# A change to a kernel

A Trainium2 kernel in raw Bass. Each change is traced through the code before it is run; then its result is given, and at the end why.

## The inputs

From the reference program:

~~~python
kernel_name = 'mk_decoder_postln_d2_seqx_r4_48f079'
~~~

The reference program's inputs, by name, type and shape:

~~~text
x: float32 [8, 256, 512]
ctx_1024: float32 [8, 256, 256]
fside_BxSx2_0: float32 [8, 256, 2]
mask_BxS2_bf1: bool [8, 256]
L0_attn_Wqkv: float32 [512, 16, 96]
L0_attn_bqkv: float32 [16, 96]
L0_attn_Wout: float32 [16, 32, 512]
L0_attn_bout: float32 [512]
L0_xattn_Wq: float32 [512, 2048]
L0_xattn_Wk: float32 [256, 1024]
L0_xattn_Wv: float32 [256, 1024]
L0_xattn_Wo: float32 [2048, 512]
L0_ffn_w1: float32 [1365, 512]
L0_ffn_w3: float32 [1365, 512]
L0_ffn_w2: float32 [512, 1365]
L1_attn_Wqa: float32 [512, 384]
L1_attn_Wqb: float32 [384, 2048]
L1_attn_Wkva: float32 [512, 192]
L1_attn_Wkvb: float32 [128, 3072]
L1_attn_Wo: float32 [2048, 512]
L1_xattn_Wq: float32 [512, 512]
L1_xattn_Wkv: float32 [256, 1024]
L1_xattn_Wout: float32 [512, 512]
L1_xattn_bout: float32 [512]
L1_ffn_w1: float32 [2048, 512]
L1_ffn_b1: float32 [2048]
L1_ffn_w2: float32 [512, 2048]
L1_ffn_b2: float32 [512]
~~~

## The kernel

This version passes the check below. Parts that the changes do not touch are left out, as marked.

~~~python
from contextlib import ExitStack
import numpy as np
import concourse.bass as bass
from concourse import mybir
ALU = mybir.AluOpType
ACT = mybir.ActivationFunctionType
AX_X = mybir.AxisListType.X
F32 = mybir.dt.float32
F32R = mybir.dt.float32r
BF16 = mybir.dt.bfloat16
I32 = mybir.dt.int32
P = 128
B, S, D = 8, 256, 512
QT = S // P
DK = D // P
# ... lines 16 to 22 left out
    def round(self, i, before=0):
# ... lines 24 to 48 left out
FIRST_STEPS = 5
NEWTON_STEPS = 10
LN_STEPS = 3 + NEWTON_STEPS + 1
def row_statistics(core, step, e, r, w, n=QT):
# ... lines 53 to 76 left out
def normalise_rows(core, step, e, r, out, w, n=QT):
# ... lines 78 to 80 left out
class Turns:
# ... lines 82 to 92 left out
    def bank(self, b, use):
        return self.numbers[b if isinstance(b, int) else 1, use] % 2
def has(b, whose):
    return not isinstance(b, int) or {"prev": b > 0, "here": b < B, "next": b < B - 1}[whose]
# ... lines 97 to 109 left out
class Room:
# ... lines 111 to 114 left out
    def ps(self, name, shape, dt=F32):
        return self.ctx.enter_context(self.nc.psum_tensor(f"{self.name}_{name}_ps", shape, dt))
# ... lines 117 to 122 left out
def opening_stage(core, wv, wo, bv, bo, x_in, xwq, xwk, xwv, xwo, ctx_T, mask_rows, kept, landing, load_ahead):
    nc = core.nc
    SH, SD = 16, 32
    H, KV, HD, CK = 16, 8, 128, 2
    QUARTERS, PER = 4, 4
# ... lines 128 to 130 left out
    PR = 3
    PARTS = 10
    FIRST, LAST = -9, HEADS + 12
    with ExitStack() as ctx:
# ... lines 135 to 143 left out
        kT = m.sb("kT", [P, 2, 2, 2, S], F32R)
# ... lines 145 to 147 left out
        nmax = m.sb("nmax", [P, PR, QT])
        p = m.sb("p", [P, PR, QT, S])
        den = m.sb("den", [P, PR, QT])
        pT = m.sb("pT", [P, 2, 2, QT, S], F32R)
# ... lines 152 to 162 left out
        a_ps = m.ps("a", [P, 2, 512])
        q_ps = m.ps("q", [P, 512])
        s_ps = m.ps("s", [P, 2, 512])
# ... lines 166 to 177 left out
        a_full, a_hi, a_out = m.sem("a_full"), m.sem("a_hi"), m.sem("a_out")
        q_full, q_hi, q_out = m.sem("q_full"), m.sem("q_hi"), m.sem("q_out")
        s_full, s_out, exped = m.sem("s_full"), m.sem("s_out"), m.sem("exped")
# ... lines 181 to 204 left out
        for g in range(QUARTERS):
            for c in range(PARTS):
                first = (-4, -4, -3, -3, -2, -2, 1, 2, 3, 4)[c] if g == 0 else PER * B * g + (-3 if c < 2 else -2 if c < 6 else 5)
                parts[first].append((g, c))
        def part(of, c):
# ... lines 210 to 218 left out
        def _(sp):
# ... lines 220 to 244 left out
            sp.wait_ge(a_full, a_at["sum", 0, 0] + 1)
# ... lines 246 to 267 left out
        def _(pool):
# ... lines 269 to 274 left out
            def add_bias(b):
                if b == 0:
                    pool.wait_ge(s0_full, 3 * 16)
                pool.wait_ge(a_full, a_at["x0", b, QT - 1] + 1)
                xb = core.x[:, b * QT:(b + 1) * QT, :]
                pool.tensor_tensor(xb, xb, bo_sb[:, :].unsqueeze(1).broadcast_to([P, QT, D]), ALU.add).then_inc(bo_in, 1)
            def split_context(u):
                pool.wait_ge(c_full, (u + 1) * 16)
                if u >= 2:
                    pool.wait_ge(a_full, a_at["v", u - 2, 0] + 1)
# ... lines 285 to 304 left out
        def _(pe):
            def a_bank(use):
                n = a_at[use]
                if n >= 2:
                    before = order[n - 2]
                    if before in out_at:
                        pe.wait_ge(a_out, out_at[before] + 1)
# ... lines 312 to 314 left out
            def summed_rows(use):
# ... lines 316 to 320 left out
                mm.then_inc(a_full, 1)
            def x_over(use, b, q):
# ... lines 323 to 329 left out
                mm.then_inc(a_full, 1)
            def first_values(use, b):
# ... lines 332 to 337 left out
                mm.then_inc(a_full, 1)
            def first_output(use, b, q):
                pe.wait_ge(a_hi, hi_at["v0", b, 0] + 1)
                pe.matmul(a_bank(use), vT[:, q * P:(q + 1) * P], wo_sum[:, :], start=True, stop=True).then_inc(a_full, 1)
            def keys(use, u):
# ... lines 343 to 352 left out
                mm.then_inc(a_full, 1)
            def values(use, u):
# ... lines 355 to 364 left out
                mm.then_inc(a_full, 1)
            def probabilities_over(use, h):
# ... lines 367 to 371 left out
                mm.then_inc(a_full, 1)
# ... lines 373 to 387 left out
            def scores(h):
                u = h // PER
                if h % PER == 0:
                    pe.wait_ge(a_out, out_at["k", u, 0] + 1)
                if h % 2 == 0:
                    pe.wait_ge(q_out, h // 2 + 1)
                if h >= 2:
                    pe.wait_ge(s_out, (h - 1) * QT)
                for q in range(QT):
                    for n, (of, by) in enumerate(PASSES):
                        mm = pe.matmul(s_ps[:, h % 2, q * S:(q + 1) * S], qT[:, of, h % 4, q * P:(q + 1) * P],
                                       kT[:, u % 2, by, h % PER // 2, :], start=(n == 0), stop=(n == 2))
                mm.then_inc(s_full, 1)
            def outputs(h):
                u, j = h // PER, h % PER // 2
                pe.wait_ge(a_out, out_at["p", h, 0] + 1)
                if h % PER == 0:
                    pe.wait_ge(a_out, out_at["v", u, 0] + 1)
# ... lines 406 to 456 left out
        def _(act):
            def high(use):
                kind, n, q = use
                at = a_at[use]
                act.wait_ge(a_full, at + 1)
                t = a_ps[:, at % 2, :]
                if kind == "p":
                    act.copy(pT[:, n % 2, 0, :, :], t.rearrange("p (k n) -> p k n", k=QT)).then_inc(a_hi, 1)
                elif kind == "k":
                    if n >= 2:
                        act.wait_ge(s_full, (n - 1) * PER)
                    act.copy(kT[:, n % 2, 0, :, :], t.rearrange("p (j n) -> p j n", j=2)).then_inc(a_hi, 1)
# ... lines 469 to 472 left out
                elif kind == "v0":
                    if n == 0:
                        act.wait_ge(summed, 3)
                    else:
                        act.wait_ge(a_full, a_at["y0", n - 1, QT - 1] + 1)
                    act.activation(vT[:, :], t[:, 0:S], ACT.Identity, bias=bv_sum[:, :]).then_inc(a_hi, 1)
                elif kind == "x0":
                    if n and q == 0:
                        act.wait_ge(a_full, a_at["v0", n - 1, 0] + 1)
# ... lines 482 to 495 left out
            for i in steps:
# ... lines 497 to 499 left out
                if 1 <= i <= HEADS:
                    h = i - 1
                    for q in range(QT):
                        act.wait_ge(s_out, h * QT + q + 1)
# ... lines 504 to 509 left out
                if i % 2 and 4 <= i < HEADS + 4:
                    pair = (i - 4) // 2
                    act.wait_ge(o_full, pair + 1)
# ... lines 513 to 516 left out
                for g, c in parts[i]:
                    if c == 0:
                        act.wait_ge(raw_kv, (g + 1) * 32)
                        if g:
                            act.wait_ge(a_full, a_at["v", g * B - 1, 0] + 1)
# ... lines 522 to 529 left out
                    act.copy(part(wh, c), part(landing, c)).then_inc(w_hi, 1)
        @block.vector
        def _(dve):
            norm = Steps(dve, norm_steps, LN_STEPS)
            first = Steps(dve, norm_steps, FIRST_STEPS)
            def low(use):
# ... lines 536 to 540 left out
                else:
                    dve.wait_ge(a_full, at + 1)
                if kind == "p":
                    of, to = t.rearrange("p (k n) -> p k n", k=QT), pT[:, n % 2, :, :, :]
                elif kind == "k":
                    of, to = t.rearrange("p (j n) -> p j n", j=2), kT[:, n % 2, :, :, :]
                elif kind == "v":
                    of, to = t.rearrange("p (k n) -> p k n", k=QT), v[:, n % 2, :, :, :]
                if kind in ("p", "k", "v"):
                    dve.tensor_tensor(to[:, 1], of, to[:, 0].bitcast(F32), ALU.subtract).then_inc(a_out, 1)
                elif kind == "y0":
# ... lines 552 to 554 left out
                    dve.tensor_tensor(xq, t, xq, ALU.add).then_inc(a_out, 1)
                else:
                    dve.tensor_copy(wo_sum[:, :], t).then_inc(a_out, 1)
# ... lines 558 to 586 left out
            for i in steps:
                if 1 <= i <= HEADS:
                    h = i - 1
                    dve.wait_ge(s_full, h + 1)
                    if h >= 2:
                        dve.wait_ge(exped, (h - 1) * QT)
                    for q in range(QT):
                        dve.tensor_tensor_reduce(ms[:, h % 2, q, :], s_ps[:, h % 2, q * S:(q + 1) * S], bias[:, h // PER % B, :],
                                                 -SCALE, 3.0e38, ALU.add, ALU.min, nmax[:, h % PR, q:q + 1]).then_inc(s_out, 1)
# ... lines 596 to 612 left out
                if i % 2 and 4 <= i < HEADS + 4:
                    pair = (i - 4) // 2
                    two = slice(2 * pair % 4, 2 * pair % 4 + 2)
                    dve.wait_ge(o_hi, pair + 1)
# ... lines 617 to 630 left out
                for b in range(B):
                    if i == PER * b - 7:
                        dve.wait_ge(a_out, out_at["y0", b, QT - 1] + 1)
# ... lines 634 to 654 left out
                for g, c in parts[i]:
                    dve.wait_ge(w_hi, g * PARTS + c + 1)
                    dve.tensor_tensor(part(wl, c), part(landing, c), part(wh, c).bitcast(F32), ALU.subtract).then_inc(w_lo, 1)
def ternary_ffn_stage(core, w1, w3, w2, count, raw, w1_full, ahead, ahead_behind):
    nc = core.nc
    FT = w1.shape[2] // P
    N = FT * DK
    RING = 3
    with ExitStack() as ctx:
# ... lines 664 to 667 left out
        MC = 4 * P
        junk = m.sb("junk", [P, MC], BF16)
        part = m.sb("part", [P, 3, N * P // MC])
# ... lines 671 to 682 left out
        a_ps = m.ps("a", [P, 2, 512])
# ... lines 684 to 690 left out
        a_full, a_hi, a_out = m.sem("a_full"), m.sem("a_hi"), m.sem("a_out")
# ... lines 692 to 697 left out
        def _(sp):
            for n, (to, of, _) in list(enumerate(flat))[1:]:
                if n == 2:
                    sp.wait_ge(tern, 1)
                sp.dma_start(to[:, :].rearrange("p (k n) -> p k n", k=of.shape[1]), of).then_inc(raw_full[n], 16)
# ... lines 703 to 714 left out
        def _(pe):
# ... lines 716 to 719 left out
            def x_over(b):
                pe.wait_ge(xs_full, b + 1)
                for q in range(QT):
                    pe.wait_ge(a_out, b * QT + q + 1)
                    for k in range(DK):
                        mm = pe.transpose(a_ps[:, q, k * P:(k + 1) * P], xs[:, q, k * P:(k + 1) * P], core.ident[:, :])
                    mm.then_inc(a_full, 1)
            def round_of(b, more):
                pe.wait_ge(a_out, b * QT + QT + QT)
# ... lines 729 to 758 left out
        def _(act):
# ... lines 760 to 767 left out
            def x_high(b):
                for q in range(QT):
                    act.wait_ge(a_full, b * QT + q + 1)
                    act.copy(xh[:, :, q * P:(q + 1) * P],
                             a_ps[:, q, :].rearrange("p (k n) -> p k n", k=DK)).then_inc(a_hi, 1)
# ... lines 773 to 785 left out
        def _(dve):
            dve.sem_inc(a_out, QT)
            dve.sem_inc(h_out, 1)
            dve.sem_inc(y_out, QT)
            for n, (of, _, to) in enumerate(flat):
                dve.wait_ge(raw_full[n], 16)
                dve.wait_ge(absed, (n + 1) * (N * P // MC))
                dve.tensor_reduce(mag[:, n:n + 1], part[:, n, :], AX_X, ALU.add).then_inc(mag_ready, 1)
# ... lines 794 to 806 left out
            def x_low(b):
                for q in range(QT):
                    dve.wait_ge(a_hi, b * QT + q + 1)
                    dve.tensor_tensor(xl[:, :, q * P:(q + 1) * P], a_ps[:, q, :].rearrange("p (k n) -> p k n", k=DK),
                                      xh[:, :, q * P:(q + 1) * P].bitcast(F32), ALU.subtract).then_inc(a_out, 1)
# ... lines 812 to 843 left out
def latent_attention_stage(core, weights, rope_cos, rope_sin):
    nc = core.nc
    H, HD, NOPE, PE_D, LORA = 16, 128, 64, 64, 128
    QL = weights["wqa"].tile.shape[2] // P
    PAIRS = H // 2
    HC = 4
    SCALE = 1.0 / float(np.sqrt(HD))
    PR = 4
# ... lines 852 to 856 left out
    with ExitStack() as ctx:
# ... lines 858 to 869 left out
        kT = m.sb("kT", [P, 4, S])
        c = m.sb("c", [P, QT, LORA])
        nmax = m.sb("nmax", [P, PR, QT])
# ... lines 873 to 879 left out
        def in_place(n, spec, **sizes):
            first = taken[0]
# ... lines 882 to 885 left out
        pT = in_place(2 * QT * S, "t q s", t=2, q=QT)
# ... lines 887 to 890 left out
        a_ps = m.ps("a", [P, 2, 512])
        s_ps = m.ps("s", [P, 2, 512])
# ... lines 893 to 897 left out
        a_full, a_out = m.sem("a_full"), m.sem("a_out")
        s_full, s_out = m.sem("s_full"), m.sem("s_out")
# ... lines 900 to 946 left out
        def _(pe):
            def a_bank(at):
                pe.wait_ge(a_out, at[0] + 1)
                return a_ps[:, at[1], :]
            def s_bank(at):
                pe.wait_ge(s_out, at[0] + 1)
                return s_ps[:, at[1], :]
            def x_over(b, at, q):
# ... lines 955 to 958 left out
                mm.then_inc(a_full, 1)
            def latents(at, x_at, j):
                if j == 0:
                    pe.wait_ge(a_out, x_at + 3)
# ... lines 963 to 968 left out
                mm.then_inc(a_full, 1)
            def latent_rows(at, q):
# ... lines 971 to 974 left out
                mm.then_inc(s_full, 1)
            def query_rows(at, l_at, chunk, q):
                if l_at is not None:
                    pe.wait_ge(a_out, l_at + 3)
# ... lines 979 to 982 left out
                mm.then_inc(s_full, 1)
            def pair_queries(b, at, j):
                if j % 2 == 0:
                    use = ("here", "rows", j // 2, QT - 1)
                    last = s_turns.at(b, use) if j else rows0_at(b)
                    pe.wait_ge(s_out, last + 3)
# ... lines 989 to 993 left out
                mm.then_inc(a_full, 1)
            def pair_keys(b, j):
                pe.wait_ge(k_out, b * PAIRS + j + 1)
                pe.matmul(k_ps[:, :], wkb_sb[:, 0, 2 * j * NOPE:2 * (j + 1) * NOPE], lT[:, QL, :],
                          start=True, stop=True).then_inc(k_full, 1)
            def pair_over(b, j):
                pair_queries(b, a_turn(b, ("here", "qT", j)), j)
                pair_keys(b, j)
            def rotated_over(b, at, q):
                if q == 0:
                    pe.wait_ge(s_out, c_at(b) + 3)
                pe.transpose(a_bank(at)[:, 0:P], pe2[:, q, :, :], core.ident[:, :]).then_inc(a_full, 1)
            def scores(b, h):
                if h % 2 == 0:
                    pe.wait_ge(a_out, a_turns.at(b, ("here", "qT", h // 2)) + 3)
                    pe.wait_ge(k_out, b * PAIRS + 1 + h // 2 + 1)
                t = s_bank(s_turn(b, ("here", "s", h, 0)))
                for q in range(QT):
                    mm = pe.matmul(t[:, q * S:q * S + (q + 1) * P], qT[:, h % 4, q * P:(q + 1) * P],
                                   kT[:, h % 4, 0:(q + 1) * P], start=True, stop=True)
                mm.then_inc(s_full, 1)
            def probabilities_over(b, h):
                pe.wait_ge(p_full, b * H + h + 1)
                t = a_bank(a_turn(b, ("here", "pT", h))).rearrange("p (k n) -> p k n", k=QT)
# ... lines 1018 to 1021 left out
                mm.then_inc(a_full, 1)
            def outputs(b, h):
                pe.wait_ge(a_out, a_turns.at(b, ("here", "pT", h)) + 3)
                if h % 2 == 0:
                    pe.wait_ge(o_out, b * PAIRS + h // 2 + 1)
                at = (h % 2) * S
                pe.matmul(o_ps[:, at:at + S], c[:, 0, :], pT[:, h % 2, 0, :], start=True, stop=False)
                mm = pe.matmul(o_ps[:, at + P:at + S], c[:, 1, :], pT[:, h % 2, 1, P:S], start=False, stop=True)
                if h % 2:
                    mm.then_inc(o_full, 1)
            def project(b, h):
                if h % 2 == 0:
                    pe.wait_ge(o_out, b * PAIRS + 1 + h // 2 + 1)
# ... lines 1035 to 1042 left out
            def round_of(b):
                for q in range(QT):
                    rotated_over(b, a_turn(b, ("here", "pe", q)), q)
                pair_over(b, 0)
                for i in range(STEPS):
                    if 1 <= i <= H:
                        scores(b, i - 1)
                    for use in s_turns.steps[i]:
                        if use[1] == "rows" and use[0] == "here":
# ... lines 1052 to 1056 left out
                    if i % 2 and (i + 1) // 2 < PAIRS:
                        pair_over(b, (i + 1) // 2)
                    if has(b, "next"):
# ... lines 1060 to 1064 left out
                        for use in s_turns.steps[i]:
                            if use[0:2] == ("next", "rows"):
# ... lines 1067 to 1074 left out
            for h in range(H):
                pe.matmul(a_bank((h, h % 2)), wvbT_sb[:, 0, h * P:(h + 1) * P], wo_sb[:, h, :],
                          start=True, stop=True).then_inc(a_full, 1)
# ... lines 1078 to 1091 left out
        def _(act):
            def bank(at):
                act.wait_ge(a_full, at[0] + 1)
                return a_ps[:, at[1], :]
            def take(at, of, n):
                t = bank(at)
                if of == "x":
                    act.copy(xT[:, :, n * P:(n + 1) * P], t.rearrange("p (k n) -> p k n", k=DK)).then_inc(a_out, 1)
                    if n == QT - 1:
                        act.sem_inc(xs_free, 1)
                elif of == "l":
                    act.copy(lT[:, n:n + 2, :], t.rearrange("p (j n) -> p j n", j=2)).then_inc(a_out, 1)
                elif of == "pe":
                    for h in range(4):
                        rows = slice(PE_D, P) if h % 2 == 0 else slice(0, PE_D)
                        cp = act.copy(kT[rows, h, n * P:(n + 1) * P], t[rows, 0:P])
                    cp.then_inc(a_out, 1)
                elif of == "qT":
                    h = 2 * n % 4
                    act.copy(qT[:, h:h + 2, :], t.rearrange("p (h n) -> p h n", h=2)).then_inc(a_out, 1)
                elif of == "pT":
                    act.copy(pT[:, n % 2, 0, :], t[:, 0:S])
                    act.copy(pT[:, n % 2, 1, P:S], t[:, S + P:2 * S]).then_inc(a_out, 1)
            def exponentials(b, h):
                act.wait_ge(s_out, s_turns.at(b, ("here", "s", h, 0)) + 3)
                for q in range(QT):
                    act.activation(p[:, h % PR, q, 0:(q + 1) * P], ms[:, h % 2, q, 0:(q + 1) * P], ACT.Exp,
                                   scale=-1.0, bias=nmax[:, h % PR, q:q + 1],
                                   accum_out=den[:, h % PR, q:q + 1]).then_inc(exped, 1)
            def pair_keys(b, j):
                act.wait_ge(k_full, b * PAIRS + j + 1)
                h = 2 * j % 4
                act.copy(kT[0:NOPE, h, :], k_ps[0:NOPE, :])
                act.copy(kT[NOPE:P, h + 1, :], k_ps[NOPE:P, :]).then_inc(k_out, 1)
            def outputs_high(b, pair):
                act.wait_ge(o_full, b * PAIRS + pair + 1)
                h = 2 * pair % 4
                act.copy(oh[:, h:h + 2, :], o_ps[:, :].rearrange("p (h n) -> p h n", h=2)).then_inc(o_hi, 1)
            def round_of(b):
                for i in range(-1, STEPS):
# ... lines 1132 to 1135 left out
                    for use in a_turns.steps[i]:
                        if has(b, use[0]):
# ... lines 1138 to 1140 left out
            act.sem_inc(a_out, 2)
            act.sem_inc(k_out, 1)
            act.sem_inc(xs_free, 1)
            for h in range(H):
                act.copy(woh[:, h, :], bank((h, h % 2))).then_inc(w_hi, 1)
            act.wait_ge(a_out, 2 + H)
# ... lines 1147 to 1154 left out
        def _(dve):
            dve.sem_inc(s_out, 2)
# ... lines 1157 to 1164 left out
            def products(of, n, q):
                co = cos[:, q, :].unsqueeze(1).broadcast_to([P, n, half])
                si = sin[:, q, :].unsqueeze(1).broadcast_to([P, n, half])
                dve.tensor_tensor(rt[:, q, 0:n, 0:half], of[:, :, 0::2], co, ALU.mult)
                dve.tensor_tensor(rt[:, q, 0:n, half:], of[:, :, 1::2], co, ALU.mult)
                dve.tensor_tensor(ru[:, q, 0:n, 0:half], of[:, :, 1::2], si, ALU.mult)
                rope.done(dve.tensor_tensor(ru[:, q, 0:n, half:], of[:, :, 0::2], si, ALU.mult))
            def sums(to, heads, q):
                dve.tensor_tensor(to[:, :, 0::2], rt[:, q, heads, 0:half], ru[:, q, heads, 0:half], ALU.subtract)
                return dve.tensor_tensor(to[:, :, 1::2], rt[:, q, heads, half:], ru[:, q, heads, half:], ALU.add)
            def latent_rows(at, q):
                dve.wait_ge(s_full, at[0] + 1)
                t = s_ps[:, at[1], :]
                dve.tensor_copy(c[:, q, :], t[:, 0:LORA])
                products(t[:, LORA:LORA + PE_D].unsqueeze(1), 1, q)
                rope.done(sums(pe2[:, q, 0:1, :], slice(0, 1), q))
                dve.tensor_copy(pe2[:, q, 1, :], pe2[:, q, 0, :]).then_inc(s_out, 1)
            def query_rows(at, chunk, q):
                dve.wait_ge(s_full, at[0] + 1)
                t = s_ps[:, at[1], :].rearrange("p (h d) -> p h d", h=HC)
                to = rows_q[:, q, chunk % 2 * HC:(chunk % 2 + 1) * HC, :]
                dve.tensor_copy(to[:, 0::2, 0:NOPE], t[:, 0::2, 0:NOPE])
                dve.tensor_copy(to[:, 1::2, PE_D:HD], t[:, 1::2, 0:NOPE])
                products(t[:, :, NOPE:HD], HC, q)
                sums(to[:, 0::2, NOPE:HD], slice(0, HC, 2), q)
                sums(to[:, 1::2, 0:PE_D], slice(1, HC, 2), q).then_inc(s_out, 1)
            def take_scores(b, at, h):
                dve.wait_ge(s_full, at[0] + 1)
# ... lines 1193 to 1195 left out
                for q in range(QT):
                    n = (q + 1) * P
                    last = dve.tensor_tensor_reduce(ms[:, h % 2, q, 0:n], s_ps[:, at[1], q * S:q * S + n],
                                                    bias[:, S - n:S], -SCALE, 3.0e38, ALU.add, ALU.min,
                                                    nmax[:, h % PR, q:q + 1])
                last.then_inc(s_out, 1)
            def finish(b, part):
                if part == 0:
# ... lines 1204 to 1208 left out
                else:
                    normalise_part(core, norm, dve, part - 1, r, lambda q: core.x[:, b * QT + q, :], w)
            def round_of(b):
                step.round(b)
                rope.round(b, ROPE_BEFORE)
                for i in range(STEPS):
# ... lines 1215 to 1226 left out
                    if has(b, "prev") and i in END_AT:
                        finish(b - 1, END_AT.index(i))
                    for use in s_turns.steps[i]:
                        if has(b, use[0]) and use[1] == "rows":
                            query_rows(s_turn(b, use), *use[2:])
                        if has(b, use[0]) and use[1] == "c":
                            latent_rows(s_turn(b, use), use[3])
                    if i >= 5 and i % 2 and i - 5 < H:
                        h = i - 5
                        dve.wait_ge(o_hi, b * PAIRS + h // 2 + 1)
                        dve.tensor_tensor(ol[:, h % 4:h % 4 + 2, :], o_ps[:, :].rearrange("p (h n) -> p h n", h=2),
                                          oh[:, h % 4:h % 4 + 2, :].bitcast(F32), ALU.subtract).then_inc(o_out, 1)
                if has(b, "next"):
                    rope.end()
                step.end()
            for h in range(H):
                dve.wait_ge(w_hi, h + 1)
                dve.tensor_tensor(wol[:, h, :], a_ps[:, h % 2, :], woh[:, h, :].bitcast(F32), ALU.subtract).then_inc(a_out, 1)
# ... lines 1245 to 1255 left out
def axial_attention_stage(core, wq, wk, wv, wo, bo, ctx_T, places):
    nc = core.nc
    H, HD, CK = 32, 16, 2
    XD = 4 * HD
    GH = 8
    G = H // GH
    PAIRS = GH // 2
    F = HD // 2
    FREQS = [float(np.float32(10000.0) ** np.float32(-j / 4)) for j in range(4)]
    QSCALE = 1.0 / float(np.sqrt(HD))
    TWO_PI = 2 * np.pi
    C1 = 6.28125
    C2 = float(np.float32(TWO_PI - C1))
    PI_BELOW = 3.1415925
    LAG = GH + 4
    PV_LAG = LAG + GH + 2
    OUT_LAG = PV_LAG + 1
    Q_AT, K_AT, V_AT, Y_AT = (8, 11), (19, 21), (15, 16), (18, 20)
    XT_AT = (3, 4)
    LN_AT = (24, 26, 28)
    def head_of(n):
        return n // GH, n % GH // 2, n % 2
    with ExitStack() as ctx:
        m = Room(nc, ctx, "s4")
        wq_sb = m.sb("wq", [P, DK, D])
        wk_sb = m.sb("wk", [P, CK, D])
        wv_sb = m.sb("wv", [P, CK, D])
# ... lines 1283 to 1297 left out
        qx = m.sb("qx", [P, G, QT, GH, XD], F32R)
        kx = m.sb("kx", [P, G, QT, GH, XD], F32R)
        qTx = m.sb("qTx", [P, 2, PAIRS, S], F32R)
        qTm = m.sb("qTm", [P, 2, PAIRS, S], F32R)
        kT = m.sb("kT", [P, H // 2, S], F32R)
        v = m.sb("v", [P, QT, H, 2 * HD])
        one = m.sb("one", [P, 2, 2 * HD])
        nmax = m.sb("nmax", [P, 2, QT, GH])
        pT = m.sb("pT", [P, 2 * GH, QT, S])
        rden = m.sb("rden", [P, S])
        oT = m.sb("oT", [P, G, S])
        r = m.sb("r", [P, QT, D])
        w = m.norm_tiles()
        t_ps = m.ps("t", [P, 2, 512])
        f_ps = m.ps("f", [P, 512])
        a_ps = m.ps("a", [P, 2, 512])
        s_ps = m.ps("s", [P, 2, 512])
        o_ps = m.ps("o", [P, 2, S])
        w_full, pos_full, c_full, c_free = m.sem("w_full"), m.sem("pos_full"), m.sem("c_full"), m.sem("c_free")
        table, angles, sines, fixed = m.sem("table"), m.sem("angles"), m.sem("sines"), m.sem("fixed")
        xs_full, xs_free = m.sem("xs_full"), m.sem("xs_free")
        t_full, t_out, f_full, f_out = m.sem("t_full"), m.sem("t_out"), m.sem("f_full"), m.sem("f_out")
        rot_full, x_full, x_free, x_steps = m.sem("rot_full"), m.sem("x_full"), m.sem("x_free"), m.sem("x_steps")
        a_full, a_out, max_full = m.sem("a_full"), m.sem("a_out"), m.sem("max_full")
        s_full, s_out, pv_done = m.sem("s_full"), m.sem("s_out"), m.sem("pv_done")
        o_out = m.sem("o_out")
        dve_steps, high_in, rden_in = m.sem("dve_steps"), m.sem("high_in"), m.sem("rden_in")
        block = ctx.enter_context(nc.Block())
        uses = {n: [] for n in range(H)}
        for g in range(G):
            for q in range(QT):
                n = GH * (g + 1) + 1 + q
                uses[n % H].append(("here" if n < H else "prev", "m", g, q))
                whose = "here" if g + 1 < G else "next"
                uses[GH * g + 3 + q].append((whose, "k", (g + 1) % G, q))
                uses[GH * g + 5 + q].append((whose, "q", (g + 1) % G, q))
# ... lines 1334 to 1337 left out
        for whose, of, at in (("next", "q", Q_AT), ("next", "k", K_AT), ("here", "v", V_AT), ("prev", "y", Y_AT)):
            for q, n in enumerate(at):
                uses[n].append((whose, of, q))
        f_turns = Turns(2 * QT, uses)
        shift = {"prev": -1, "here": 0, "next": 1}
        @block.sync
        def _(sp):
            sp.dma_start(pos[...], places).then_inc(pos_full, 16)
            for to, of in ((wq_sb, wq), (wk_sb, wk), (wv_sb, wv), (bo_sb, bo), (wo_sb, wo)):
                sp.dma_start(to[...], of).then_inc(w_full, 16)
# ... lines 1348 to 1351 left out
        def _(pool):
# ... lines 1353 to 1360 left out
            for e in range(2):
                for part in range(2):
                    pool.memset(one[:, e, part * HD:(part + 1) * HD], 1.0 if e == part else 0.0)
            pool.wait_ge(fixed, 1)
            n = G * QT * GH
            for rows in (qx, kx):
                rows = rows[:, :, :, :, :].rearrange("p s q h d -> p (s q h) d")
                cp = pool.tensor_copy(rows[:, :, 3 * HD + 2:XD], blank[:, 0:HD - 2].unsqueeze(1).broadcast_to([P, n, HD - 2]))
            pool.tensor_copy(rows[:, :, 3 * HD:3 * HD + 2],
                             core.ones[:, 0:2 * n].rearrange("p (n t) -> p n t", t=2)).then_inc(fixed, 1)
            step = Steps(pool, x_steps, G)
            def split(b):
                step.round(b)
                for g in range(G):
# ... lines 1375 to 1378 left out
                    heads = slice(GH * g, GH * (g + 1))
                    pool.tensor_copy(qx[:, g, :, :, 3 * HD:3 * HD + 2].rearrange("p q h d -> p (q h) d"),
                                     blank[:, 0:2].unsqueeze(1).broadcast_to([P, QT * GH, 2]))
                    for q in range(QT):
                        for which, to in enumerate((qx, kx)):
                            to = to[:, g, q, :, :].rearrange("p h (c d) -> p h c d", c=4)
                            both = rot[:, which, q, heads, :].unsqueeze(2).broadcast_to([P, GH, 2, HD])
                            high = to[:, :, 0:2, :] if which == 0 else to[:, :, 0:3:2, :]
                            cp = pool.tensor_copy(high, both)
                    step.done(cp)
                    for q in range(QT):
                        for which, to in enumerate((qx, kx)):
                            to = to[:, g, q, :, :].rearrange("p h (c d) -> p h c d", c=4)
                            low = to[:, :, 2 - which, :]
                            cp = pool.tensor_tensor(low, rot[:, which, q, heads, :], to[:, :, 0, :].bitcast(F32),
                                                    ALU.subtract)
                    cp.then_inc(x_full, 1)
                    if g == 1 and has(b, "next"):
                        rows_of(b + 1)
                step.end()
            split(0)
            for b in range(1, B - 1):
                split(b)
            split(B - 1)
        @block.tensor
        def _(pe):
            def rows_over(b, at, bank, of, g, q):
                if of == "x":
                    pe.wait_ge(xs_full, b + 1)
                elif of == "m":
                    pe.wait_ge(max_full, b * G + g + 1)
                else:
                    pe.wait_ge(x_full, b * G + g + 1)
                pe.wait_ge(t_out, at + 1)
                for k in range(4):
                    to = t_ps[:, bank, k * P:(k + 1) * P]
                    if of == "x":
                        mm = pe.transpose(to, xs[:, q, k * P:(k + 1) * P], core.ident[:, :])
                    else:
                        rows = (kx if of == "k" else qx)[:, g, q, 2 * k:2 * k + 2, :]
                        mm = pe.transpose(to.bitcast(F32R), rows, identr[:, :])
                mm.then_inc(t_full, 1)
            def project(b, at, of, q, x_at=None):
                if of == "q" and q == 0:
                    pe.wait_ge(t_out, x_at + 3)
                if of == "k" and q == 0:
                    pe.wait_ge(c_full, b * 16 + 16)
                if of == "y" and q == 0:
                    pe.wait_ge(o_out, b * G + 1 + G)
                over, weights, blocks = {"q": (xT, wq_sb, DK), "k": (cT, wk_sb, CK), "v": (cT, wv_sb, CK),
                                         "y": (oT, wo_sb, G)}[of]
                pe.wait_ge(f_out, at + 1)
                for k in range(blocks):
                    mm = pe.matmul(f_ps[:, :], over[:, k, q * P:(q + 1) * P], weights[:, k, :],
                                   start=(k == 0), stop=(k == blocks - 1))
                mm.then_inc(f_full, 1)
            def greatest(b, n):
                g, pair, e = head_of(n)
                if n % GH == 0:
                    last = ("here", "q", g, QT - 1) if g else ("next", "q", g, QT - 1)
                    if g:
                        pe.wait_ge(t_out, t_turns.at(b, last) + 3)
                    elif isinstance(b, int) and b == 0:
# ... lines 1442 to 1467 stand in the diff
                for e in range(2):
                    for k in range(QT):
                        for part in range(2):
                            for pair in range(PAIRS):
                                ones_or_values = one[:, e, :] if part else v[:, k, GH * g + 2 * pair + e, :]
                                mm = pe.matmul(o_ps[32 * pair:32 * pair + 32, part, :], ones_or_values,
                                               pT[:, GH * (g % 2) + 2 * pair + e, k, :],
                                               start=(e == 0 and k == 0 and part == 0),
                                               stop=(e == 1 and k == QT - 1 and part == 1))
                mm.then_inc(pv_done, 1)
            def steps_of(b):
                for n in range(H):
                    if n % 2 == 0 and has(b, "here"):
                        greatest(b, n)
                    for use in t_turns.steps[n]:
                        if has(b, use[0]):
                            rows_over(b + shift[use[0]], t_turns.at(b, use), t_turns.bank(b, use), *use[1:])
                    whose = "prev" if n < LAG else "here"
                    if n % 2 == 0 and has(b, whose):
                        scores(b, whose, (n - LAG) % H)
                    whose = "prev" if n < PV_LAG else "here"
                    if n % GH == PV_LAG % GH and has(b, whose):
                        if whose == "here" and n == PV_LAG:
                            pe.wait_ge(f_out, f_turns.at(b, ("here", "v", QT - 1)) + 2)
                        outputs(b + shift[whose], (n - PV_LAG) % H // GH)
                    for use in f_turns.steps[n]:
                        if has(b, use[0]):
                            x_at = t_turns.at(b, ("next", "x", 0, QT - 1)) if use[1] == "q" else None
                            project(b + shift[use[0]], f_turns.at(b, use), *use[1:], x_at=x_at)
            for q in range(QT):
                rows_over(0, q, q % 2, "x", 0, q)
            pe.wait_ge(w_full, 5 * 16)
            for n in range(2 * QT):
# ... lines 1501 to 1509 left out
        @block.scalar
        def _(act):
            act.sem_inc(t_out, 2)
            act.sem_inc(s_out, 2)
            act.sem_inc(xs_free, 1)
            act.sem_inc(pv_done, 2)
            act.sem_inc(x_free, G)
            act.wait_ge(angles, 1)
            act.activation(sincos[:, :, :, :], ang[:, :, :, :, :].rearrange("p t n a f -> p t n (a f)"),
                           ACT.Sin).then_inc(sines, 1)
            def rows_over(at, bank, of, g, q):
                act.wait_ge(t_full, at + 1)
                t = t_ps[:, bank, :].rearrange("p (k n) -> p k n", k=4)
                cols = slice(q * P, (q + 1) * P)
                if of == "x":
                    act.copy(xT[:, :, cols], t).then_inc(t_out, 1)
                    if q == QT - 1:
                        act.sem_inc(xs_free, 1)
                elif of == "k":
                    act.copy(kT[:, PAIRS * g:PAIRS * (g + 1), cols], t).then_inc(t_out, 1)
                else:
                    act.copy((qTx if of == "q" else qTm)[:, g % 2, :, cols], t).then_inc(t_out, 1)
                    if (of, q) == ("m", QT - 1):
                        act.sem_inc(x_free, 1)
            def exponentials(b, j):
# ... lines 1535 to 1542 stand in the diff
                        if has(b, use[0]):
                            rows_over(t_turns.at(b, use), t_turns.bank(b, use), *use[1:])
                    whose = "prev" if n < LAG else "here"
                    if has(b, whose):
                        exponentials(b + shift[whose], (n - LAG) % H)
            for q in range(QT):
                rows_over(q, q % 2, "x", 0, q)
            act.wait_ge(fixed, 2)
            for n in range(2 * QT):
                rows_over(QT + n, n % 2, "kq"[n // QT], 0, n % QT)
# ... lines 1553 to 1558 left out
        def _(dve):
            dve.sem_inc(f_out, 1)
            dve.sem_inc(a_out, 2)
# ... lines 1562 to 1584 left out
            def rotate(b, at, j):
# ... lines 1586 to 1599 left out
                to = rot[:, which, q, :, :]
                dve.tensor_tensor(to[:, :, 0::2], rt[:, q, :, 0:F], ru[:, q, :, 0:F], ALU.subtract)
                dve.tensor_tensor(to[:, :, 1::2], rt[:, q, :, F:HD], ru[:, q, :, F:HD], ALU.add).then_inc(rot_full, 1)
# ... lines 1603 to 1608 left out
                dve.tensor_copy(v[:, q, 1::2, HD:2 * HD], t[:, 1::2, :]).then_inc(f_out, 1)
                if q == QT - 1:
                    dve.sem_inc(c_free, 1)
            def sums(b, at, q):
                if q == 0:
                    step.round(b)
                dve.wait_ge(f_full, at + 1)
                dve.tensor_tensor(r[:, q, :], f_ps[:, :], bo_sb[:, :], ALU.add).then_inc(f_out, 1)
                dve.wait_ge(f_out, at + 2)
                step.done(dve.tensor_tensor(r[:, q, :], r[:, q, :], core.x[:, b * QT + q, :], ALU.add))
# ... lines 1619 to 1625 stand in the diff
                    high, low = qx[:, g, :, :, 3 * HD], qx[:, g, :, :, 3 * HD + 1]
                    dve.tensor_copy(high, nmax[:, g % 2, :, :]).then_inc(high_in, 1)
                    dve.wait_ge(high_in, b * G + g + 1)
                    dve.tensor_tensor(low, nmax[:, g % 2, :, :], high.bitcast(F32), ALU.subtract).then_inc(max_full, 1)
            def sums_of_outputs(b, g):
                dve.wait_ge(pv_done, b * G + 2 + g + 1)
                dve.reciprocal(rden[:, :], o_ps[:, 1, :]).then_inc(rden_in, 1)
            def scaled_outputs(b, g):
                dve.wait_ge(rden_in, b * G + g + 1)
                dve.tensor_tensor(oT[:, g, :], o_ps[:, 0, :], rden[:, :], ALU.mult).then_inc(o_out, 1)
            def steps_of(b):
                for n in range(H):
                    if has(b, "here"):
                        greatest(b, n)
                    for whose, of, q in f_turns.steps[n - 1] if n else []:
                        if has(b, whose):
                            at = f_turns.at(b, (whose, of, q))
# ... lines 1643 to 1648 left out
                    for at, take in ((OUT_LAG, sums_of_outputs), (OUT_LAG + 1, scaled_outputs)):
                        whose = "prev" if n < at else "here"
                        if n % 8 == at % 8 and has(b, whose):
                            take(b + shift[whose], (n - at) % H // 8)
                    if has(b, "prev"):
# ... lines 1654 to 1669 left out
def quantised_ffn_stage(core, w1, b1, w2, b2):
    nc = core.nc
    INNER = w1.shape[2]
    IK = INNER // P
    IC = INNER // 512
    EPS_RMS, EPS_Q = 1e-6, 1e-5
    N = DK * IK
# ... lines 1677 to 1681 left out
    with ExitStack() as ctx:
# ... lines 1683 to 1686 left out
        part = m.sb("part", [P, 2, N])
# ... lines 1688 to 1705 left out
        a_ps = m.ps("a", [P, 2, 1024], BF16)
        v_ps = m.ps("v", [P, 4, 512])
        y_ps = m.ps("y", [P, 2, 512])
# ... lines 1709 to 1713 left out
        a_full, a_out = m.sem("a_full"), m.sem("a_out")
# ... lines 1715 to 1719 left out
        a_turns = Turns(QT, {0: [("prev", "h", q, half) for q in range(QT) for half in range(2)],
# ... lines 1721 to 1725 left out
        def _(sp):
            for n, (of, _, k) in enumerate(sources):
                half = slice(n % 2 * k, n % 2 * k + k)
# ... lines 1729 to 1733 left out
        def _(pe):
            def rows_over(at, bank, of, q, half):
                pe.wait_ge(a_out, at + 1)
                rows, n = (hq, IK // 2) if of == "h" else (xq, DK)
                for k in range(n):
                    c = (half * n + k) * P
                    mm = pe.transpose(a_ps[:, bank, k * P:(k + 1) * P], rows[:, q, c:c + P], core.identb[:, :])
                mm.then_inc(a_full, 1)
            def x_over_next(b):
                if has(b, "next"):
                    for q in range(QT):
                        pe.wait_ge(xq_full, (b + 2) * QT + q + 1)
                        use = ("next", "x", q, 0)
                        rows_over(a_turns.at(b, use), a_turns.bank(b, use), *use[1:])
# ... lines 1748 to 1754 left out
            def gelus_over(b, q):
                pe.wait_ge(hq_full, (b - 1) * QT + q + 1)
                for half in range(2):
                    use = ("prev", "h", q, half)
                    rows_over(a_turns.at(b, use), a_turns.bank(b, use), *use[1:])
            def second_product(b, q):
                pe.wait_ge(a_out, a_turns.at(b, ("prev", "h", q, 1)) + 3)
# ... lines 1762 to 1765 left out
            def round_of(b):
                if has(b, "here"):
                    pe.wait_ge(a_out, x_over(b, QT - 1) + 3)
                for q in range(QT):
                    if has(b, "here"):
                        first_product(b, q)
                    if has(b, "prev"):
# ... lines 1773 to 1775 left out
                if has(b, "prev"):
# ... lines 1777 to 1795 left out
        def _(act):
            def rows_over(at, bank, of, q, half):
                act.wait_ge(a_full, at + 1)
                if of == "h":
                    act.copy(hqT[:, q, 8 * half:8 * half + 8, :],
                             a_ps[:, bank, :].rearrange("p (k n) -> p k n", k=8)).then_inc(a_out, 1)
                else:
                    act.copy(xqT[:, q, :, :], a_ps[:, bank, 0:D].rearrange("p (k n) -> p k n", k=DK)).then_inc(a_out, 1)
            def signs(n):
                _, to, k = sources[n]
                act.wait_ge(raw_full[n], 16)
                half = slice(n % 2 * k, n % 2 * k + k)
                act.activation(to[:, half, :], raw[n][:, :].rearrange("p (k n) -> p k n", k=k),
                               ACT.Sign).then_inc(signed, 1)
            def round_of(b):
                late = [("prev", "h", q, half) for q in range(QT) for half in range(2)] if has(b, "prev") else []
                if has(b, "here"):
                    for n in range(H_USES):
# ... lines 1814 to 1818 left out
                        if n == FIRST_EVAC and late:
                            for use in late[:2]:
                                rows_over(a_turns.at(b, use), a_turns.bank(b, use), *use[1:])
                            late = late[2:]
                if has(b, "here"):
# ... lines 1824 to 1827 left out
                for use in late:
                    rows_over(a_turns.at(b, use), a_turns.bank(b, use), *use[1:])
# ... lines 1830 to 1832 left out
                if has(b, "next"):
                    for q in range(QT):
                        use = ("next", "x", q, 0)
                        rows_over(a_turns.at(b, use), a_turns.bank(b, use), *use[1:])
                if has(b, "here"):
# ... lines 1838 to 1840 left out
            act.sem_inc(a_out, 2)
# ... lines 1842 to 1856 left out
        def _(pool):
            def x_bounded(b):
                for q in range(QT):
                    if not isinstance(b, int) or b > 0:
                        pool.wait_ge(a_full, x_over(b - 1, q) + 1)
# ... lines 1862 to 1875 left out
        def _(dve):
# ... lines 1877 to 1889 left out
            def magnitudes(j):
# ... lines 1891 to 1896 left out
                dve.tensor_reduce(mag[:, j:j + 1], part[:, j, :], AX_X, ALU.add).then_inc(mag_ready, 1)
# ... lines 1898 to 1968 left out
def decoder_kernel(nc, a, out):
    with ExitStack() as ctx:
# ... lines 1971 to 1975 left out
        core = Core(nc, x, ident, identb, ones, waits)
        def rows(name):
# ... lines 1978 to 1982 left out
        with ExitStack() as one:
            lw = {"wqb": Weight(nc, one, "l1_wqb", [P, 3, 16 * P], rows("l1_wqb"))}
            raw1 = lw["wqb"].tile[...].rearrange("p k n -> p (k n)")[:, 0:raw_n]
            def load_w1(sp):
                sp.dma_start(raw1.rearrange("p (k n) -> p k n", k=D // P), rows("l0_w1T")).then_inc(w1_full, 16)
# ... lines 1988 to 2049 left out
~~~

## The check

Each version is built for the chip and then run in the instruction-level simulator with its race detector on. The run must end, and the outputs must be finite and agree with the reference within bounds. A version can fail by a data race, a semaphore race, a deadlock, NaN or inf, wrong values, a read of memory that it has not written, or a refusal by the build. The simulator fills memory that was never written with NaN and refuses most reads of bytes that still belong to an earlier tile. The race detector takes semaphore waits and drains, with what follows from them, as order. Queue order serves between TensorE's matmuls and transposes, except in the row-tile case below; on another engine it does not order a compute instruction's write after an earlier compute instruction's read, whatever the distance. It also counts as data races, when nothing orders them, two engines on one PSUM bank and 32-partition quadrant, reads included; two matmuls from different row tiles of one tiling mode into one bank and quadrant; and two Pool instructions in which different Q7 cores both read or both write the same 16 partitions, the cores being counted from each operand's start partition. A wait on an engine's compute instruction covers its earlier compute instructions. Most reads of SBUF or PSUM bytes last written under another tensor's name are refused, padding included.

## Change 1, to the kernel above

~~~diff
--- before.py
+++ after.py
@@ -1442,26 +1442,24 @@
                         pe.wait_ge(t_out, 3 * QT + 2)
                     else:
                         pe.wait_ge(t_out, t_turns.at(b - 1, last) + 3)
-                pe.wait_ge(a_out, b * H + n + 2)
                 for q in range(QT):
+                    pe.wait_ge(a_out, b * H + n + q + 1)
                     for e in range(2):
                         rows = slice(XD * e, XD * (e + 1))
                         mm = pe.matmul(a_ps[:, e, q * S:(q + 1) * S], qTx[rows, g % 2, pair, q * P:(q + 1) * P],
                                        kT[rows, PAIRS * g + pair, :], start=True, stop=True)
-                        if q == QT - 1:
-                            mm.then_inc(a_full, 1)
+                    mm.then_inc(a_full, 1)
             def scores(b, whose, n):
                 g, pair, e = head_of(n)
                 if n % GH == 0:
                     pe.wait_ge(t_out, t_turns.at(b, (whose if g == G - 1 else "here", "m", g, QT - 1)) + 3)
-                pe.wait_ge(s_out, (b + shift[whose]) * H + n + 2)
                 for k in range(QT):
+                    pe.wait_ge(s_out, (b + shift[whose]) * H + n + k + 1)
                     for e in range(2):
                         rows = slice(XD * e, XD * (e + 1))
                         mm = pe.matmul(s_ps[:, e, k * S:(k + 1) * S], kT[rows, PAIRS * g + pair, k * P:(k + 1) * P],
                                        qTm[rows, g % 2, pair, :], start=True, stop=True)
-                        if k == QT - 1:
-                            mm.then_inc(s_full, 1)
+                    mm.then_inc(s_full, 1)
             def outputs(b, g):
                 pe.wait_ge(s_out, b * H + 2 + GH * (g + 1))
                 pe.wait_ge(o_out, b * G + g + 1)
@@ -1535,8 +1533,8 @@
                 if j % GH == 0:
                     act.wait_ge(pv_done, b * G + j // GH + 1)
                 act.wait_ge(s_full, b * H + j + 1)
-                act.activation(pT[:, j % (2 * GH), :, :], s_ps[:, j % 2, :].rearrange("p (k n) -> p k n", k=QT),
-                               ACT.Exp).then_inc(s_out, 1)
+                first, k = j % (2 * GH) // 2 * 2, j % 2
+                act.activation(pT[:, first:first + 2, k, :], s_ps[:, :, k * S:(k + 1) * S], ACT.Exp).then_inc(s_out, 1)
             def steps_of(b):
                 for n in range(H):
                     for use in t_turns.steps[n]:
@@ -1619,7 +1617,7 @@
             def greatest(b, n):
                 g, pair, e = head_of(n)
                 dve.wait_ge(a_full, b * H + n + 1)
-                dve.tensor_reduce(nmax[:, g % 2, :, 2 * pair + e], a_ps[:, n % 2, :].rearrange("p (q k) -> p q k", q=QT),
+                dve.tensor_reduce(nmax[:, g % 2, n % 2, 2 * pair:2 * pair + 2], a_ps[:, :, n % 2 * S:(n % 2 + 1) * S],
                                   AX_X, ALU.max, negate=True).then_inc(a_out, 1)
                 if n % GH == GH - 1:
                     dve.wait_ge(a_out, b * H + 2 + n + 1)
~~~

### Trace

1. The diff, hunk by hunk, all in `axial_attention_stage` (H = 32, GH = 8, QT = 2, S = 256, XD = 64).
- Hunk 1a, PE `greatest`: the wait on `a_out` moves into the q loop with threshold `b * H + n + q + 1`. `a_full` is incremented once per q, on the e = 1 matmul. It touches `a_ps` [P, 2, 512].
- Hunk 1b, PE `scores`: the same move for `s_out` and `s_full`, per k. It touches `s_ps` [P, 2, 512].
- Hunk 2, ACT `exponentials`: reads `s_ps[:, :, k * S:(k + 1) * S]` and writes `pT[:, first:first + 2, k, :]`.
- Hunk 3, DVE `greatest`: reads `a_ps[:, :, n % 2 * S:(n % 2 + 1) * S]` and writes `nmax[:, g % 2, n % 2, 2 * pair:2 * pair + 2]`.

2. Bank geometry. `a_ps` and `s_ps` are fp32 [P, 2, 512], so each index e covers 512 × 4 = 2048 bytes. The Trainium skill, "PSUM — Partial Sum Buffer", gives a bank as 2 KiB per partition, 512 fp32 values. Index e is therefore one bank, and the halves q = 0 (columns 0–255) and q = 1 (columns 256–511) share it. Each matmul output has 128 partitions, all four quadrants. Before the change a reader took one whole bank, `n % 2`. After it a reader takes one column half of both banks.

3. Counts on `a_full` and `a_out`. Could the new thresholds fail to be met? PE calls `greatest` for even n only, and `dve.sem_inc(a_out, 2)` presets `a_out` to 2.
- b = 0, n = 0: q = 0 waits `a_out` ≥ 1 and q = 1 waits ≥ 2. The preset meets both. `a_full` goes to 1, then 2.
- DVE n = 0 waits `a_full` ≥ 1 and brings `a_out` to 3. DVE n = 1 waits ≥ 2 and brings it to 4.
- n = 2: q = 0 waits ≥ 3 (DVE reduce 0), q = 1 waits ≥ 4 (reduce 1).
- Middle trip, b = 3, n = 16: thresholds 113 and 114, met by global reduces 110 and 111, which are n = 14 and 15 of b = 3.
- Last trip, b = 7, n = 30: thresholds 255 and 256, met by reduces 252 and 253. `a_full` ends at 256, the value DVE n = 31 waits for.

There are still two increments per PE call. The highest threshold per call equals the old `b * H + n + 2`, so no wait needs more than before. No cycle forms.

4. Byte-level order on `a_ps`. Is a half overwritten before it is read? PE (n, q) writes half q of both banks after reduce n − 2 + q, and that reduce is the one that read half q, since `n % 2` selects the half. The increment sits on the e = 1 matmul, and by the check a wait on it covers the e = 0 matmul before it. Read after write and write after read hold for the bytes themselves.

5. Bank-level order on `a_ps`, first trip. Can DVE read a bank while PE writes its other half?
- PE issues (q = 0, e = 0) and (q = 0, e = 1), and the second increments `a_full` to 1.
- PE then passes `pe.wait_ge(a_out, b * H + n + q + 1)` = 2 on the preset alone. It writes `a_ps[:, 0, 256:512]` and `a_ps[:, 1, 256:512]`.
- DVE n = 0 passes `dve.wait_ge(a_full, b * H + n + 1)` = 1 and reads `a_ps[:, :, 0:256]`, both banks, all 128 partitions.

DVE's wait covers only the q = 0 matmuls. PE's wait for q = 1 is met by the preset, which precedes the reduce. No semaphore path orders the q = 1 matmuls and reduce 0 either way. The same skill page states that two engines on one bank and quadrant collide even at disjoint columns, and the check counts this pairing as a data race. It arises at b = 0, n = 0, from the waits alone, on any schedule.

6. The same conflict on later trips. At n = 2, q = 0 waits only for reduce 0 (`a_out` ≥ 3) and writes columns 0–255 of both banks. Reduce 1 may still be reading columns 256–511 of those banks. The old wait, ≥ 4, covered reduce 1. Every pair repeats both overlaps through b = 7.

7. Row tiles. Does the change put two row tiles into one bank? `rows = slice(XD * e, XD * (e + 1))` gives row tile 0–63 for e = 0 and 64–127 for e = 1. The destination is `a_ps[:, e, ...]` or `s_ps[:, e, ...]`, so each row tile keeps its own bank throughout. That rule is met.

8. Counts and banks on `s_ps`. `act.sem_inc(s_out, 2)` presets `s_out` to 2.
- First `scores` call, head 0 at step 12: k = 0 waits ≥ 1, k = 1 waits ≥ 2, both met at once. `s_full` goes to 1, then 2.
- ACT j = 0 waits `s_full` ≥ 1 and reads `s_ps[:, :, 0:256]` while the k = 1 matmuls may write columns 256–511 of both banks.
- Head 2: k = 0 waits ≥ 3 and may overlap ACT j = 1.

The totals match as in step 3. This is a second PE-against-ACT bank conflict of the same kind, later in PE program order than step 5.

9. Values and coverage of `nmax`. The input has shape [P, 2, 256] and reduces along X to [P, 2], which matches `2 * pair:2 * pair + 2`. With n = 0: q = 0, heads 0–1. With n = 1: q = 1, heads 0–1. With n = 7: q = 1, heads 6–7. Eight reduces fill all QT × GH = 16 entries of slot `g % 2` before `dve.wait_ge(a_out, b * H + 2 + n + 1)` at n = 7, which needs 10, the value after reduce 7. The copy into `qx` reads fully written data.

10. Values and coverage of `pT`. j = 0: first = 0, k = 0. j = 1: first = 0, k = 1. j = 15: first = 14, k = 1. j = 31: `31 % 16 // 2 * 2` = 14. Bank e goes to head slot first + e, which `outputs` reads as `GH * (g % 2) + 2 * pair + e`. A group's eight activations stay inside its eight slots, so `pv_done` at `j % GH == 0` and `pe.wait_ge(s_out, b * H + 2 + GH * (g + 1))` still guard them.

11. Legality. Each new read is one PSUM input spanning two banks, by a step of 512 elements within the tensor's row. The Trainium skill, "Advanced Engine Details and Errata", says trn2 lets one instruction read several PSUM banks. Outputs are fp32 in SBUF, and no allocation changes. The printed lines give the build no ground for refusal.

12. Weighing. Counts balance, the indices map correctly and the operands are legal, so deadlock, wrong values, unwritten reads and a refusal are not expected first. The first fault should be step 5: DVE's first reduce over both banks of `a_ps` is unordered with PE's q = 1 matmuls into the same banks and quadrants. The overlaps of steps 6 and 8 follow. The forecast is a data race by PSUM bank conflict.

Verdict before the run: it fails with a data race (chance of passing: 3 in 100).

### Result

The version failed with a data race.

~~~text
PsumBankConflict: PSUM bank conflict (core 0): DVE READ(s4_a_ps) and the earlier PE WRITE(s4_a_ps) both use PSUM bank 3, partitions 0-31, and nothing orders them: the earlier instruction is PE instruction #9630 and engine DVE is only synchronized with PE instructions through #9629.
Prior Instruction I-22779 :  PE Matmult wait:S[s4_a_out]>=2 out=[dt.float32@s4_a_ps_set+256:[[1024, 128], [1, 256]]] in=[dt.float32r@s4_kT_set:[[4096, 64], [1, 256]], dt.float32r@s4_qTx_set+128:[[2048, 64], [1, 128]]] start_tensor_calc=True stop_tensor_calc=True tile_size=(64, 128) tile_position=(0, 0) 
Current Instruction I-28017 : DVE TensorReduce wait:S[s4_a_full]>=1 out=[dt.float32@s4_nmax_set:[[32, 128], [1, 2]]] in=[dt.float32@s4_a_ps_set:[[1024, 128], [512, 2], [1, 256]]] op=AluOpType.max axis=AxisListType.X negate=True  update:S[s4_a_out]++1
~~~

## Why change 1 failed

Another version passed the same check. Against the failing version (the hunks that bear on the fault; 4 others are left out):

~~~diff
--- before.py
+++ after.py
@@ -1308,9 +1308,9 @@
         oT = m.sb("oT", [P, G, S])
         r = m.sb("r", [P, QT, D])
         w = m.norm_tiles()
-        t_ps = m.ps("t", [P, 2, 512])
+        t_ps = m.ps("t", [P, 512])
         f_ps = m.ps("f", [P, 512])
-        a_ps = m.ps("a", [P, 2, 512])
+        a_ps = m.ps("a", [P, 3, 512])
         s_ps = m.ps("s", [P, 2, 512])
         o_ps = m.ps("o", [P, 2, S])
         w_full, pos_full, c_full, c_free = m.sem("w_full"), m.sem("pos_full"), m.sem("c_full"), m.sem("c_free")
@@ -1442,24 +1442,28 @@
                         pe.wait_ge(t_out, 3 * QT + 2)
                     else:
                         pe.wait_ge(t_out, t_turns.at(b - 1, last) + 3)
-                for q in range(QT):
-                    pe.wait_ge(a_out, b * H + n + q + 1)
-                    for e in range(2):
-                        rows = slice(XD * e, XD * (e + 1))
-                        mm = pe.matmul(a_ps[:, e, q * S:(q + 1) * S], qTx[rows, g % 2, pair, q * P:(q + 1) * P],
-                                       kT[rows, PAIRS * g + pair, :], start=True, stop=True)
-                    mm.then_inc(a_full, 1)
-            def scores(b, whose, n):
+                pe.wait_ge(a_out, max(b * H + n, 1))
+            def scores_wait(b, whose, n):
                 g, pair, e = head_of(n)
                 if n % GH == 0:
                     pe.wait_ge(t_out, t_turns.at(b, (whose if g == G - 1 else "here", "m", g, QT - 1)) + 3)
-                for k in range(QT):
-                    pe.wait_ge(s_out, (b + shift[whose]) * H + n + k + 1)
-                    for e in range(2):
+                pe.wait_ge(s_out, (b + shift[whose]) * H + n + 1)
+            def products(b, n, j):
+                for part in range(QT):
+                    if n is not None:
+                        g, pair, e = head_of(n)
                         rows = slice(XD * e, XD * (e + 1))
-                        mm = pe.matmul(s_ps[:, e, k * S:(k + 1) * S], kT[rows, PAIRS * g + pair, k * P:(k + 1) * P],
+                        mm = pe.matmul(a_ps[:, (b * H + n) % 3, part * S:(part + 1) * S], qTx[rows, g % 2, pair, part * P:(part + 1) * P],
+                                       kT[rows, PAIRS * g + pair, :], start=True, stop=True)
+                        if part == QT - 1:
+                            mm.then_inc(a_full, 1)
+                    if j is not None:
+                        g, pair, e = head_of(j)
+                        rows = slice(XD * e, XD * (e + 1))
+                        mm = pe.matmul(s_ps[:, j % 2, part * S:(part + 1) * S], kT[rows, PAIRS * g + pair, part * P:(part + 1) * P],
                                        qTm[rows, g % 2, pair, :], start=True, stop=True)
-                    mm.then_inc(s_full, 1)
+                        if part == QT - 1:
+                            mm.then_inc(s_full, 1)
             def outputs(b, g):
                 pe.wait_ge(s_out, b * H + 2 + GH * (g + 1))
                 pe.wait_ge(o_out, b * G + g + 1)
@@ -1475,14 +1479,15 @@
                 mm.then_inc(pv_done, 1)
             def steps_of(b):
                 for n in range(H):
-                    if n % 2 == 0 and has(b, "here"):
-                        greatest(b, n)
+                    whose = "prev" if n < LAG else "here"
+                    if has(b, whose):
+                        scores_wait(b, whose, (n - LAG) % H)
+                    if has(b, "here"):
+                        greatest_wait(b, n)
+                    products(b, n if has(b, "here") else None, (n - LAG) % H if has(b, whose) else None)
                     for use in t_turns.steps[n]:
                         if has(b, use[0]):
                             rows_over(b + shift[use[0]], t_turns.at(b, use), t_turns.bank(b, use), *use[1:])
-                    whose = "prev" if n < LAG else "here"
-                    if n % 2 == 0 and has(b, whose):
-                        scores(b, whose, (n - LAG) % H)
                     whose = "prev" if n < PV_LAG else "here"
                     if n % GH == PV_LAG % GH and has(b, whose):
                         if whose == "here" and n == PV_LAG:
@@ -1533,8 +1538,8 @@
                 if j % GH == 0:
                     act.wait_ge(pv_done, b * G + j // GH + 1)
                 act.wait_ge(s_full, b * H + j + 1)
-                first, k = j % (2 * GH) // 2 * 2, j % 2
-                act.activation(pT[:, first:first + 2, k, :], s_ps[:, :, k * S:(k + 1) * S], ACT.Exp).then_inc(s_out, 1)
+                act.activation(pT[:, j % (2 * GH), :, :], s_ps[:, j % 2, :].rearrange("p (k n) -> p k n", k=QT),
+                               ACT.Exp).then_inc(s_out, 1)
             def steps_of(b):
                 for n in range(H):
                     for use in t_turns.steps[n]:
@@ -1617,7 +1622,7 @@
             def greatest(b, n):
                 g, pair, e = head_of(n)
                 dve.wait_ge(a_full, b * H + n + 1)
-                dve.tensor_reduce(nmax[:, g % 2, n % 2, 2 * pair:2 * pair + 2], a_ps[:, :, n % 2 * S:(n % 2 + 1) * S],
+                dve.tensor_reduce(nmax[:, g % 2, :, 2 * pair + e], a_ps[:, (b * H + n) % 3, :].rearrange("p (q k) -> p q k", q=QT),
                                   AX_X, ALU.max, negate=True).then_inc(a_out, 1)
                 if n % GH == GH - 1:
                     dve.wait_ge(a_out, b * H + 2 + n + 1)
~~~

Each index of `a_ps` [P, 2, 512] is one bank. The change increments `a_full` after each q, and the reduce reads `a_ps[:, :, 0:256]` at n = 0, half of both banks. PE's q = 1 wait, `a_out` ≥ 2, is met by `dve.sem_inc(a_out, 2)`, so I-22779 writes columns 256–511 of bank 3. I-28017 waits `a_full` ≥ 1, which covers only the q = 0 matmuls, through #9629.

The rule is in the check and in the Trainium skill, "PSUM — Partial Sum Buffer": two engines on one bank and quadrant collide, even at disjoint columns. The passing kernel read one whole bank, incremented only at `q == QT - 1`, and waited `b * H + n + 2` before both halves.

The repair cures the fault. Head N = `b * H + n` fills bank N % 3, increments at `part == QT - 1`, and waits `max(N, 1)`, which covers reduce N − 3, that bank's last reader. The second fault, on `s_ps`, is gone too: ACT reads bank `j % 2` whole, and PE's `s_out` wait covers the activation two heads back.

A chip would be harmed when the accesses overlap: that page gives status 1004 and mostly wrong reads (not run).

The trace in hindsight. Step 5 decided it and named the reported pair, with both thresholds right.

Step 6, "Every pair repeats both overlaps", is likely false. For b = 1 to 6, `project` at step 19 waits on `f_out` for the use of step 18, which DVE takes after reduce 19. So q = 0 at n = 20 follows reduce 19, and likewise n = 22 follows reduce 21. This rests on left-out lines of `Turns` and the DVE dispatch, which step 6 did not consider.

The counts of steps 3, 8, 9 and 10 recount correctly. The result settles step 11: the build accepted the two-bank reads. The `s_ps` conflict of step 8 and the values of steps 9 and 10 were not run.

To carry over. When a change re-slices a PSUM handoff from whole banks to column halves, check each wait by bank and quadrant: the reader's wait must cover every matmul into each bank it touches, and the writer's wait must cover the last reader of that bank. On the first trip, test whether the preset alone meets the writer's wait.
